# A change to a kernel

A Trainium2 kernel in raw Bass. Each change is traced through the code before it is run; then its result is given, and at the end why.

## The inputs

From the reference program:

~~~python
kernel_name = 'mk_flamingo_gated_d1_seqx_r8_33a254'
~~~

The reference program's inputs, by name, type and shape:

~~~text
x: float32 [16, 128, 256]
ctx_2048: float32 [16, 128, 256]
g_xattn: float32 [1]
g_ffn: float32 [1]
L0_xattn_ssm_kernel: float32 [16, 256]
L0_xattn_D: float32 [16]
L0_ffn_Wg: float32 [256, 8]
L0_ffn_W1: float32 [8, 256, 352]
L0_ffn_W3: float32 [8, 256, 352]
L0_ffn_W2: float32 [8, 352, 256]
L0_ffn_sw1: float32 [256, 352]
L0_ffn_sw3: float32 [256, 352]
L0_ffn_sw2: float32 [352, 256]
~~~

## The kernel

This version passes the check below. Parts that the changes do not touch are left out, as marked.

~~~python
from contextlib import ExitStack
import concourse.bass as bass
from concourse import mybir
F32 = mybir.dt.float32
F32R = mybir.dt.float32r
I32 = mybir.dt.int32
ALU = mybir.AluOpType
ACT = mybir.ActivationFunctionType
AX_X = mybir.AxisListType.X
P = 128
B, CH, L = 16, 128, 256
DH = 8
H = CH // DH
BLK = L // P
NG = 4
GB = B // NG
PL = BLK * GB
NPL = 36
KVH = NPL * PL
QPL = 12
CW = QPL * PL
E, HID, CAP = 8, 352, B * CH // 8
KPAD = L + P - 1
HC = (0, 128, HID - 128)
AGAIN = 2 * 128 - HC[2]
GUW, DW = 2 * 2 * HID, 3 * L
ROW = L + 2
EPS = 1e-5
UNITS = H // 2
CONV = NG * UNITS
XRING, BRING = 3, 3
F0_SLOT = 17
OUT_OF_RANGE = 4096.0
SHARED_USES = 31
SLOTS = F0_SLOT + SHARED_USES
SPLIT_SLOT = 12
SETS = 5
WIDE_USES = CONV + 2 - F0_SLOT
SGS = 3
LAG = 1
PRODS = 2
KVQ = 4 * KVH
KVRING = 5
TERMS = 4
STEPS = {
    "ln1_stats": 0, "ln1_scale": 1, "ln1_apply": 2, "turn_q": 4,
    "residual": 2, "ln2_stats": 3, "ln2_scale": 4, "ln2_apply": 5, "turn_xT": 6, "logits": 7,
    "exp": 7, "places": 9, "gate": 9, "scatter": 10,
}
PREPARING = ("ln1_stats", "ln1_scale", "ln1_apply", "turn_q")
def due(step, s):
    g, late = divmod(s - STEPS[step], UNITS)
    g += 1 if step in PREPARING else -1
    low = 1 if step in PREPARING else 0
    return g if late == 0 and low <= g < NG else -1
def kv_due(s):
    g, u = divmod(s, UNITS)
    return (g + 1, u // 2) if u % 2 == 0 and g + 1 < NG else (-1, 0)
def transposing_uses():
    uses = [("q", 0, 0), ("q", 0, 1)]
    for s in range(SLOTS):
        for what, step, parts in (("r", "residual", 2), ("q", "turn_q", 2), ("xT", "turn_xT", 2),
                                  ("logits", "logits", 1), ("pos", "places", 1)):
            if due(step, s) >= 0:
                uses += [(what, due(step, s), k) for k in range(parts)]
    uses += [("xe", e, 0) for e in range(E)]
    return uses
TP = transposing_uses()
TP_AT = {use: n for n, use in enumerate(TP)}
BY_ACT = {"q": True, "xT": False, "xe": True, "r": False, "logits": False, "pos": False}
def feed_forward_uses():
    uses = []
    for n in range(16):
        uses += [("gu", n, 0), ("gu", n, 1)]
        if n > 0:
            uses += [("y", n - 1, 0)]
        uses += [("gu", n, 2)]
    return uses + [("y", 15, 0)]
FU = feed_forward_uses()
FU_AT = {use: n for n, use in enumerate(FU)}
GU_SEQ = [use for use in FU if use[0] == "gu"]
GU_NUM = {use: n for n, use in enumerate(GU_SEQ)}
def build(nc, x, ctxt, kpad, skip_d, g_x, g_f, wg, w1, w3, w2, sw1, sw3, sw2, out):
    xd = nc.dram_tensor("xd_scratch", (E * CAP, ROW), F32, kind="Internal").ap()
    base = nc.dram_tensor("base_scratch", (B * CH, L), F32, kind="Internal").ap()
    out_rows = out.rearrange("b c l -> (b c) l")
    with ExitStack() as ctx:
        def sb(name, shape, dt=F32):
            return ctx.enter_context(nc.sbuf_tensor(name, shape, dt))
        def sem(name):
            return ctx.enter_context(nc.semaphore(name))
# ... lines 92 to 95 left out
        half = sb("half", [P, 2, H * TERMS * 64])
        xn = sb("xn", [P, GB, L])
        xrow = sb("xrow", [P, 2, GB, ROW])
        xTh = sb("xTh", [P, 2, 2, GB * P], F32R)
        xTl = sb("xTl", [P, 2, 2, GB * P], F32R)
        wg_sb = sb("wg_sb", [P, 2, E])
        wgh = sb("wgh", [P, 2, E], F32R)
        wgl = sb("wgl", [P, 2, E], F32R)
        w_gu = sb("w_gu", [P, 2, GUW])
        w_d = sb("w_d", [P, 3, DW])
        wh_gu = sb("wh_gu", [P, GUW], F32R)
        wl_gu = sb("wl_gu", [P, GUW], F32R)
        qr = sb("qr", [P, 2, H * QPL * PL])
        prod = sb("prod", [P, PRODS, 2 * 512])
        xeT = sb("xeT", [P, 2, 2, CAP])
        sg = sb("sg", [P, SGS, 256])
        hT = sb("hT", [P, 2, 3, 256])
        stats = sb("stats", [P, GB, 6])
        mv = sb("mv", [P, GB, 2])
        veps = sb("veps", [P, GB])
        mneg = sb("mneg", [P, GB])
        rstd = sb("rstd", [P, GB])
        nbias = sb("nbias", [P, GB])
        mhalf = sb("mhalf", [P, GB])
        ident = sb("ident", [P, P])
# ... lines 121 to 143 left out
        after, o = kv, 0
        xe = after[:, o:o + XRING * 2 * ROW].rearrange("p (i t n) -> p i t n", i=XRING, t=2)
        o += XRING * 2 * ROW
        bg = after[:, o:o + BRING * 2 * L].rearrange("p (i t n) -> p i t n", i=BRING, t=2)
        o += BRING * 2 * L
        fin = after[:, o:o + 4 * L].rearrange("p (i t n) -> p i t n", i=2, t=2)
        after = half[:, :, :].rearrange("p i n -> p (i n)")
        gu_set = [w_gu[:, 0, :], w_gu[:, 1, :]]
        down_set = [w_d[:, 0, :], w_d[:, 1, :]]
        shared_down = w_d[:, 2, :]
        for i in range(SETS - 2):
            o = i * (GUW + DW)
            gu_set.append(after[:, o:o + GUW])
            down_set.append(after[:, o + GUW:o + GUW + DW])
        tok = sb("tok", [P, E, 2], I32)
        tv = sb("tv", [P, 2])
        z = [ctx.enter_context(nc.psum_tensor(f"z{i}", [P, 2, 512], F32)) for i in range(2)]
        fb = [ctx.enter_context(nc.psum_tensor(f"fb{i}", [P, 512], F32)) for i in range(2)]
        tp = [ctx.enter_context(nc.psum_tensor(f"tp{i}", [P, 512], F32)) for i in range(2)]
# ... lines 163 to 165 left out
        toep_in = [sem(f"toep_in{k}") for k in range(4)]
        small_in = sem("small_in")
        shared_gu_in = sem("shared_gu_in")
        shared_down_in = sem("shared_down_in")
        gu_in = [sem(f"gu_in{i}") for i in range(SETS)]
        down_in = [sem(f"down_in{i}") for i in range(SETS)]
        wg_high = sem("wg_high")
        wg_low = sem("wg_low")
        w_high = sem("w_high")
        w_low_dve = sem("w_low_dve")
        w_low_pool = sem("w_low_pool")
        xd_zeroed = sem("xd_zeroed")
        pool_consts = sem("pool_consts")
        dve_consts = sem("dve_consts")
# ... lines 180 to 192 left out
        tp_ready = sem("tp_ready")
        tp_free_act = sem("tp_free_act")
        tp_free_dve = sem("tp_free_dve")
        f_ready = sem("f_ready")
        silu_done = sem("silu_done")
        x_high = sem("x_high")
        f_free = sem("f_free")
# ... lines 200 to 213 left out
        def view(t, off, dims, parts=P):
            a = t[:]
            row = a.ap[0][0]
            return bass.AP(a.tensor, a.offset + off, [[row, parts], *dims])
        def tp_wait(eng, n):
            if n >= 2:
                by_act = BY_ACT[TP[n - 2][0]]
                count = sum(BY_ACT[TP[k][0]] == by_act for k in range(n - 1))
                eng.wait_ge(tp_free_act if by_act else tp_free_dve, count)
        def f_bank(n):
            if n < WIDE_USES:
                return fb[n % 2][:, :], n - 2
            m = n - WIDE_USES + WIDE_USES % 2
            k = m % 6
            bank = fb[k][:, :] if k < 2 else z[(k - 2) // 2][:, k % 2, :]
            if m < 2:
                return bank, n - 2
            return bank, (n - 6 if m >= 6 else None)
        def plain(ap):
            return ap.bitcast(F32)
        def turned_high(eng, n):
            eng.wait_ge(x_high, sum(use[0] == "xT" for use in TP[:n + 1]))
        def hidden_free(eng, blk):
            if blk >= 2:
                eng.wait_ge(f_ready, FU_AT[("y", blk - 2, 0)] + 1)
        norms = [("ln1", 0)]
        for s in range(SLOTS):
            norms += [(what, due(what + "_stats", s)) for what in ("ln1", "ln2") if due(what + "_stats", s) >= 0]
        NORM_AT = {what: n for n, what in enumerate(norms)}
        def norm_read(eng, n):
            what, g = norms[n]
            eng.wait_ge(xn_done if what == "ln1" else xrow_done, g + 1)
        def load_rows(sp, e):
            if e == 0:
                for i in range(2):
                    sp.wait_ge(scattered[i], 16 * B // 2)
            if e >= XRING:
                sp.wait_ge(tp_ready, TP_AT[("xe", e - XRING, 0)] + 1)
                sp.wait_ge(tok_done, e - XRING + 1)
                sp.wait_ge(f_free, FU_AT[("y", 8 + e - XRING, 0)] + 1)
            sp.dma_start(xe[:, e % XRING, :, :],
                         xd[e * CAP:(e + 1) * CAP, :].rearrange("(t p) n -> p t n", p=P)).then_inc(xe_in[e % XRING], 16)
        def kv_planes(g, c, o, a, dims_kv, dims_ct):
            return (view(kv, (4 * g + c) % KVRING * KVQ + o, [[KVH, 4], *dims_kv]),
                    view(ct, (g % 2) * H * CW + 4 * c * CW + a, [[CW, 4], *dims_ct]))
        def kv_products(eng, g, c, first, done):
            n = 4 - first
            dst, left = kv_planes(g, c, 64 * first, 0, [[64, n], [1, 64]], [[0, n], [1, 64]])
            _, right = kv_planes(g, c, 0, PL * first, [], [[PL, n], [1, 64]])
            eng.tensor_tensor(dst, left, right, ALU.mult)
            dst, left = kv_planes(g, c, 256, 0, [[1, 32]], [[1, 32]])
            _, right = kv_planes(g, c, 0, 32, [], [[1, 32]])
            eng.tensor_tensor(dst, left, right, ALU.mult).then_inc(done, 1)
        def kv_place_free(eng, g, c):
            eng.wait_ge(ctx_in[g], 16)
            if 4 * g + c >= KVRING:
                eng.wait_ge(z_ready, 2 * (4 * g + c - KVRING) + 2)
        def multiply(eng, s, src, zc, stride):
            g, u = divmod(s, UNITS)
            q0 = (g % 2) * H * CW + 2 * u * CW
            p0 = (s % PRODS) * 1024
            def mul(o, zo, qo, od, zd, qd):
                return eng.tensor_tensor(view(prod, p0 + o, [[512, 2], *od]), view(src, zc + zo, [[stride, 2], *zd]),
                                         view(qr, q0 + qo, [[CW, 2], *qd]), ALU.mult)
            mul(0, 0, 0, [[64, 4], [1, 64]], [[64, 4], [1, 64]], [[PL, 4], [1, 64]])
            mul(256, 256, 32, [[32, 2], [1, 32]], [[0, 2], [1, 32]], [[32, 2], [1, 32]])
            mul(320 + 8, 64, 0, [[72, 2], [1, 64]], [[64, 2], [1, 64]], [[0, 2], [1, 64]])
            mul(448 + 24, 192, 0, [[1, 40]], [[1, 40]], [[1, 40]])
            return mul(320, 192 + 40, 40, [[72, 3], [1, 8]], [[8, 3], [1, 8]], [[8, 3], [1, 8]])
        block = ctx.enter_context(nc.Block())
        @block.sync
        def _(sp):
            def load_ctx(g):
                if g >= 2:
                    sp.wait_ge(kv_pool, 4 * (g - 2) + 3)
                    sp.wait_ge(kv_square, 4 * (g - 2) + 3)
                    if g == 2:
                        sp.wait_ge(kv_dve, 1)
                sp.dma_start(ct[:, g % 2, :], ctxt[g]).then_inc(ctx_in[g], 16)
            def load_x(g):
                sp.dma_start(x_sb[:, GB * g:GB * (g + 1), :],
                             x[GB * g:GB * (g + 1)].rearrange("b c l -> c b l")).then_inc(x_in[g], 16)
            def load_toeplitz(k):
                src = bass.AP(kpad.tensor, kpad.offset + 4 * k * KPAD, [[1, P], [KPAD, 4], [1, L]])
                sp.dma_start(toep[:, 4 * k:4 * k + 4, :], src).then_inc(toep_in[k], 16)
            def load_gu(dst, a1, a3, done):
                for m, a in ((0, a1), (1, a3)):
                    sp.dma_start(dst[:, m * 2 * HID:(m + 1) * 2 * HID].rearrange("p (k n) -> p k n", k=2),
                                 a.rearrange("(k p) n -> p k n", p=P)).then_inc(done, 16)
            def load_down(dst, a2, done):
                sp.dma_start(dst[:, 0:2 * L].rearrange("p (k n) -> p k n", k=2),
                             a2[0:256, :].rearrange("(k p) n -> p k n", p=P)).then_inc(done, 16)
                sp.dma_start(dst[AGAIN:P, 2 * L:3 * L], a2[256:HID, :]).then_inc(done, 16)
            def load_expert(e):
                if e == 0:
                    sp.wait_ge(w_low_dve, 1)
                    sp.wait_ge(w_low_pool, 1)
                if e == 2:
                    sp.wait_ge(tp_ready, TP_AT[("r", NG - 1, 1)] + 1)
                    sp.wait_ge(pool_consts, 7)
                if e >= SETS:
                    sp.wait_ge(f_ready, FU_AT[("y", 8 + e - SETS, 0)] + 1)
                load_gu(gu_set[e % SETS], w1[e], w3[e], gu_in[e % SETS])
                load_down(down_set[e % SETS], w2[e], down_in[e % SETS])
# ... lines 318 to 323 left out
            sp.dma_start(gates[:, 1:2], bass.AP(g_f.tensor, g_f.offset, [[0, P], [1, 1]])).then_inc(small_in, 16)
            sp.dma_start(wg_sb[:, :, :], wg.rearrange("(k p) e -> p k e", p=P)).then_inc(small_in, 16)
            for k in range(1, 4):
                load_toeplitz(k)
            load_ctx(1)
            load_x(1)
            load_gu(gu_set[0], sw1, sw3, shared_gu_in)
            load_down(shared_down, sw2, shared_down_in)
            load_x(2)
            load_x(3)
            load_ctx(2)
            sp.wait_ge(dve_consts, 5)
            xd_flat = xd.rearrange("(p q r) n -> q p (r n)", p=P, q=4)
# ... lines 337 to 341 left out
            for n in range(8):
                sp.wait_ge(f_free, FU_AT[("y", n, 0)] + 1)
                for dst in (out, base.rearrange("(b c) l -> b c l", c=CH)):
                    sp.dma_start(dst[2 * n:2 * n + 2].rearrange("b c l -> c b l"),
# ... lines 346 to 358 left out
        def _(pool):
            linked = [0]
            def chain(ins):
                linked[0] += 1
                ins.then_inc(plink, 1)
                pool.wait_ge(plink, linked[0])
            def scale_and_bias(n):
                pool.wait_ge(stats_done, n + 1)
                if n >= 1:
                    norm_read(pool, n - 1)
                chain(pool.tensor_tensor(rstd[:, :], veps[:, :], mhalf[:, :], ALU.pow))
                pool.tensor_tensor(nbias[:, :], mneg[:, :], rstd[:, :], ALU.mult).then_inc(rstd_done, 1)
# ... lines 371 to 388 left out
            def add_halves(s):
                g, u = divmod(s, UNITS)
                pool.wait_ge(prods, s + 1)
                if g >= 2 and u == 0:
                    pool.wait_ge(tp_ready, TP_AT[("r", g - 2, 1)] + 1)
                o = (s % PRODS) * 1024
                first, second = (view(prod, o + i * 256, [[64, TERMS], [512, 2], [1, 64]]) for i in range(2))
                pool.tensor_tensor(view(half, (g % 2) * H * 256 + 2 * u * 64, [[H * 64, TERMS], [64, 2], [1, 64]]),
                                   first, second, ALU.add).then_inc(halved, 1)
            def split_up():
                pool.wait_ge(w_high, 1)
                up = slice(2 * HID, 4 * HID)
                pool.tensor_tensor(wl_gu[:, up], gu_set[0][:, up], plain(wh_gu[:, up]),
                                   ALU.subtract).then_inc(w_low_pool, 1)
            for s in range(SLOTS):
                for what in ("ln1", "ln2"):
                    if due(what + "_scale", s) >= 0:
                        scale_and_bias(NORM_AT[(what, due(what + "_scale", s))])
                if LAG <= s < CONV + LAG:
# ... lines 408 to 412 left out
                if s == CONV + 3:
                    pool.wait_ge(z_ready, CONV)
                    pool.memset(bg[:, :, :, :], 0.0).then_inc(pool_consts, 1)
                    pool.wait_ge(tp_ready, TP_AT[("r", NG - 1, 1)] + 1)
                    for i in range(2, SETS):
                        last = pool.memset(down_set[i][0:AGAIN, 2 * L:3 * L], 0.0)
# ... lines 419 to 437 left out
            def gather(e):
                pool.wait_ge(tok_done, e + 1)
                if e == 0:
                    pool.wait_ge(base_stored, 16 * 16)
                    pool.wait_ge(pool_consts, 7)
                if e >= BRING:
                    pool.wait_ge(f_free, FU_AT[("y", 8 + e - BRING, 0)] + 1)
                for t in range(2):
                    pool.indirect_dma_start(
                        out=bg[:, e % BRING, t, :], out_offset=None, in_=base,
                        in_offset=bass.IndirectOffsetOnAxis(ap=tok[:, e, t:t + 1], axis=0),
                        bounds_check=B * CH - 1, oob_is_err=False).then_inc(gathered[e % BRING], 16)
# ... lines 450 to 460 left out
        def _(act):
            def normalise(n, dst, free):
                what, g = norms[n]
                act.wait_ge(rstd_done, n + 1)
                free()
                for b in range(GB):
                    last = act.activation(dst(b), x_sb[:, GB * g + b, :], ACT.Identity,
                                          bias=nbias[:, b:b + 1], scale=rstd[:, b:b + 1])
                last.then_inc(xn_done if what == "ln1" else xrow_done, 1)
            def norm1(g):
                def free():
                    if g >= 1:
                        act.wait_ge(tp_ready, TP_AT[("q", g - 1, 1)] + 1)
                normalise(NORM_AT[("ln1", g)], lambda b: xn[:, b, :], free)
            def norm2(g):
                def free():
                    if g == 1:
                        act.wait_ge(xd_zeroed, 16 * 4)
                    if g >= 2:
                        act.wait_ge(scattered[g % 2], 16 * GB)
                normalise(NORM_AT[("ln2", g)], lambda b: xrow[:, g % 2, b, 0:L], free)
            def squares(g, c):
                kv_place_free(act, g, c)
                dst, src = kv_planes(g, c, 0, 0, [[1, 64]], [[1, 64]])
                act.activation(dst, src, ACT.Square).then_inc(kv_square, 1)
            def q_copy(g):
                o = (g % 2) * H * QPL * PL
                if g >= 2:
                    act.wait_ge(prods, UNITS * (g - 1))
                for k in range(BLK):
                    n = TP_AT[("q", g, k)]
                    act.wait_ge(tp_ready, n + 1)
                    act.activation(view(qr, o + GB * k, [[QPL * PL, H], [PL, DH], [1, GB]]),
                                   view(tp[n % 2], 0, [[DH, H], [1, DH], [P, GB]]),
                                   ACT.Copy).then_inc(tp_free_act, 1)
                act.wait_ge(tp_free_act, sum(BY_ACT[k[0]] for k in TP[:TP_AT[("q", g, 1)] + 1]))
                act.activation(view(qr, o + DH * PL, [[QPL * PL, H], [1, 4 * PL]]),
                               view(qr, o, [[QPL * PL, H], [1, 4 * PL]]), ACT.Copy).then_inc(q_done, 1)
            def xT_high(g):
                if g >= 2:
                    act.wait_ge(f_ready, FU_AT[("gu", 2 * (g - 2) + 1, 2)] + 1)
                for k in range(2):
                    n = TP_AT[("xT", g, k)]
                    act.wait_ge(tp_ready, n + 1)
                    act.activation(xTh[:, g % 2, k, :], tp[n % 2][:, :], ACT.Copy).then_inc(x_high, 1)
            def exponentials(g):
                act.wait_ge(shifted, g + 1)
                if g >= 1:
                    act.wait_ge(gate_done, g)
                act.activation(ex[:, :, :], sh[:, :, :], ACT.Exp).then_inc(exp_done, 1)
            def silu(n):
                kind, blk, c = FU[n]
                if kind != "gu":
                    return
                k = GU_NUM[FU[n]]
                act.wait_ge(f_ready, n + 1)
                if k >= SGS:
                    act.wait_ge(f_free, FU_AT[GU_SEQ[k - SGS]] + 1)
                bank, _ = f_bank(n)
                act.activation(sg[:, k % SGS, :], bank[:, 0:256], ACT.Silu).then_inc(silu_done, 1)
            def xe_copy(e):
                n = TP_AT[("xe", e, 0)]
                act.wait_ge(tp_ready, n + 1)
                if e >= 2:
                    act.wait_ge(f_ready, FU_AT[("gu", 8 + e - 2, 2)] + 1)
                act.activation(xeT[:, e % 2, :, :], tp[n % 2][:, :].rearrange("p (k n) -> p k n", k=2),
                               ACT.Copy).then_inc(tp_free_act, 1)
            def weights_high():
                act.wait_ge(shared_gu_in, 32)
                act.activation(wh_gu[:, :], gu_set[0], ACT.Copy).then_inc(w_high, 1)
            act.wait_ge(small_in, 16 * 4)
            act.activation(tg[:, :], gates[:, :], ACT.Tanh).then_inc(tanh_done, 1)
            act.activation(wgh[:, :, :], wg_sb[:, :, :], ACT.Copy).then_inc(wg_high, 1)
            norm1(0)
            for c in range(1, 4):
                squares(0, c)
            q_copy(0)
            for s in range(SLOTS):
                if s >= F0_SLOT:
                    silu(s - F0_SLOT)
                if kv_due(s)[0] >= 0:
                    squares(*kv_due(s))
                if due("ln1_apply", s) >= 0:
                    norm1(due("ln1_apply", s))
                if due("turn_q", s) >= 0:
                    q_copy(due("turn_q", s))
# ... lines 547 to 561 left out
        def _(dve):
            linked = [0]
            def chain(ins):
                linked[0] += 1
                ins.then_inc(link, 1)
                dve.wait_ge(link, linked[0])
            def norm_stats(n):
                what, g = norms[n]
                if n >= 1:
                    dve.wait_ge(rstd_done, n)
                for b in range(GB):
                    ins = dve.bn_stats(stats[:, b, :], x_sb[:, GB * g + b, :])
                chain(ins)
                for b in range(GB):
                    ins = dve.bn_aggr(mv[:, b, :], stats[:, b, :])
                chain(ins)
                dve.tensor_scalar(veps[:, :], mv[:, :, 1], EPS, None, ALU.add)
                dve.tensor_scalar(mneg[:, :], mv[:, :, 0], -1.0, None, ALU.mult).then_inc(stats_done, 1)
            def products(s):
                dve.wait_ge(z_ready, s + 1)
                dve.wait_ge(q_done, s // UNITS + 1)
                if s >= PRODS:
                    dve.wait_ge(halved, s - PRODS + 1)
                multiply(dve, s, z[s % 2], 0, 512).then_inc(prods, 1)
            def first_residual(g):
                for k in range(2):
                    n = TP_AT[("r", g, k)]
                    dve.wait_ge(tp_ready, n + 1)
                    if g == 0 and k == 0:
                        dve.wait_ge(tanh_done, 1)
                    xb = x_sb[:, GB * g + 2 * k:GB * g + 2 * k + 2, :].rearrange("p b l -> p (b l)")
                    ins = dve.scalar_tensor_tensor(out=xb, in0=tp[n % 2][:, :], scalar=tg[:, 0:1], in1=xb,
                                                   op0=ALU.mult, op1=ALU.add)
                    ins.then_inc(tp_free_dve, 1)
                dve.wait_ge(tp_free_dve, sum(not BY_ACT[k[0]] for k in TP[:n + 1]))
            def bcast(t):
                return view(t, 0, [[1, GB], [0, E]])
            def choose(g):
# ... lines 600 to 620 left out
                dve.wait_ge(onehot, g + 1)
            def gate(g):
                dve.wait_ge(exp_done, g + 1)
                chain(dve.tensor_reduce(se[:, :], ex[:, :, :], AX_X, ALU.add))
                chain(dve.reciprocal(gp[:, :], se[:, :]))
                if g == 1:
                    dve.wait_ge(xd_zeroed, 16 * 4)
                if g >= 2:
                    dve.wait_ge(scattered[g % 2], 16 * GB)
                dve.tensor_scalar(xrow[:, g % 2, :, L], gp[:, :], tg[:, 1:2], None,
                                  ALU.mult).then_inc(gate_done, 1)
            def slot_of_token(g):
                n = TP_AT[("pos", g, 0)]
                pos = view(tp[n % 2], 0, [[E, GB], [1, E]])
                dve.wait_ge(tp_ready, n + 1)
                chain(dve.tensor_scalar(t1[:, :, :], pos, float(CAP), OUT_OF_RANGE, ALU.is_ge, ALU.mult))
                ins = dve.tensor_tensor(t2[:, :, :], pos, t1[:, :, :], ALU.add)
                ins.then_inc(tp_free_dve, 1)
                dve.wait_ge(tp_free_dve, sum(not BY_ACT[k[0]] for k in TP[:n + 1]))
                chain(dve.tensor_tensor(t3[:, :, :], t2[:, :, :], ebase[:, :, :], ALU.add))
                chain(dve.tensor_tensor(t2[:, :, :], t3[:, :, :], oh[:, GB * g:GB * (g + 1), :], ALU.mult))
                chain(dve.tensor_reduce(slotf[:, :], t2[:, :, :], AX_X, ALU.add))
                dve.tensor_copy(dest[:, GB * g:GB * (g + 1)], slotf[:, :]).then_inc(dest_done, 1)
            def feed_forward(n):
                kind, blk, c = FU[n]
                bank, _ = f_bank(n)
                if kind == "gu":
                    k = GU_NUM[FU[n]]
                    dve.wait_ge(silu_done, k + 1)
                    hidden_free(dve, blk)
                    dve.tensor_tensor(hT[:, blk % 2, c, :], bank[:, 256:512], sg[:, k % SGS, :],
                                      ALU.mult).then_inc(f_free, 1)
                elif blk < 8:
                    dve.wait_ge(f_ready, n + 1)
                    xb = x_sb[:, 2 * blk:2 * blk + 2, :].rearrange("p b l -> p (b l)")
                    dve.scalar_tensor_tensor(out=xb, in0=bank, scalar=tg[:, 1:2], in1=xb,
                                             op0=ALU.mult, op1=ALU.add).then_inc(f_free, 1)
                else:
                    e = blk - 8
                    dve.wait_ge(f_ready, n + 1)
                    dve.wait_ge(gathered[e % BRING], 32 * (e // BRING + 1))
                    if e >= 2:
                        dve.wait_ge(stored[e % 2], 32 * (e // 2))
                    for t in range(2):
                        ins = dve.scalar_tensor_tensor(
                            out=fin[:, e % 2, t, :], in0=bank[:, t * L:(t + 1) * L],
                            scalar=xe[:, e % XRING, t, L:L + 1], in1=bg[:, e % BRING, t, :],
                            op0=ALU.mult, op1=ALU.add)
                    ins.then_inc(f_free, 1)
            def turned_low(g, k):
                n = TP_AT[("xT", g, k)]
                turned_high(dve, n)
                dve.tensor_tensor(xTl[:, g % 2, k, :], tp[n % 2][:, :], plain(xTh[:, g % 2, k, :]),
                                  ALU.subtract).then_inc(tp_free_dve, 1)
            def weights_low():
                dve.wait_ge(w_high, 1)
                gate_cols = slice(0, 2 * HID)
                dve.tensor_tensor(wl_gu[:, gate_cols], gu_set[0][:, gate_cols], plain(wh_gu[:, gate_cols]),
                                  ALU.subtract).then_inc(w_low_dve, 1)
            def tokens_of_slots(e):
                dve.wait_ge(xe_in[e % XRING], 16 * (e // XRING + 1))
                v = xe[:, e % XRING, :, L + 1]
                chain(dve.tensor_scalar(tv[:, :], v, 0.0, OUT_OF_RANGE, ALU.is_equal, ALU.mult))
                ins = dve.scalar_tensor_tensor(out=tok[:, e, :], in0=tv[:, :], scalar=-1.0, in1=v,
                                               op0=ALU.add, op1=ALU.add)
                ins.then_inc(tok_done, 1)
                dve.wait_ge(tok_done, e + 1)
            dve.memset(mhalf[:, :], -0.5).then_inc(dve_consts, 1)
            dve.memset(ones[:, :], 1.0).then_inc(dve_consts, 1)
            dve.memset(zeros, 0.0).then_inc(dve_consts, 1)
            dve.memset(acc[:, 0, :], 0.0).then_inc(dve_consts, 1)
            dve.memset(w_d[0:AGAIN, :, 2 * L:3 * L], 0.0).then_inc(dve_consts, 1)
            dve.wait_ge(dve_consts, 5)
            def add_skip(k):
                dve.wait_ge(toep_in[k], 16)
                for h in range(4 * k, 4 * k + 4):
                    dve.scalar_tensor_tensor(out=toep[:, h, 0:P], in0=anti[:, :], scalar=d_bc[:, h:h + 1],
                                             in1=toep[:, h, 0:P], op0=ALU.mult, op1=ALU.add).then_inc(diag_added, 1)
            dve.wait_ge(ctx_first, 16)
            kv_products(dve, 0, 0, 0, kv_dve)
            dve.wait_ge(x_in[0], 16)
            norm_stats(0)
            dve.wait_ge(small_in, 16 * 4)
            dve.wait_ge(pool_consts, 2)
            for k in range(4):
                add_skip(k)
            dve.wait_ge(wg_high, 1)
            dve.tensor_tensor(wgl[:, :, :], wg_sb[:, :, :], plain(wgh[:, :, :]), ALU.subtract).then_inc(wg_low, 1)
            for s in range(SLOTS):
                if s < CONV:
                    products(s)
                if s >= F0_SLOT:
                    feed_forward(s - F0_SLOT)
                if due("residual", s) >= 0:
                    first_residual(due("residual", s))
                if due("ln1_stats", s) >= 0:
                    dve.wait_ge(x_in[due("ln1_stats", s)], 16)
                    norm_stats(NORM_AT[("ln1", due("ln1_stats", s))])
                if due("ln2_stats", s) >= 0:
# ... lines 720 to 738 left out
        def _(pe):
            def convolve(s):
                g, u = divmod(s, UNITS)
                c = u // 2
                if g == 0 and c == 0:
                    pe.wait_ge(kv_dve, 1)
                else:
                    pe.wait_ge(kv_pool, 4 * g + c)
                    pe.wait_ge(kv_square, 4 * g + c)
                if g == 0:
                    pe.wait_ge(diag_added, 2 * u + 2)
                if s >= 2:
                    pe.wait_ge(prods, s - 1)
                for k in range(2):
                    h = 2 * u + k
                    o = (4 * g + c) % KVRING * KVQ + h % 4 * KVH
                    pe.matmul(view(z[s % 2], k * 512 + GB, [[PL, NPL], [1, GB]]), toep[:, h, P:2 * P],
                              view(kv, o, [[PL, NPL], [1, GB]]), start=True, stop=False,
                              skip_group_check=True)
                    mm = pe.matmul(z[s % 2][:, k, 0:KVH], toep[:, h, 0:P], view(kv, o, [[1, KVH]]),
                                   start=False, stop=True, skip_group_check=True)
                mm.then_inc(z_ready, 1)
            def turn_q(g):
                pe.wait_ge(xn_done, g + 1)
                for k in range(BLK):
                    n = TP_AT[("q", g, k)]
                    tp_wait(pe, n)
                    for b in range(GB):
                        mm = pe.transpose(tp[n % 2][:, b * P:(b + 1) * P], xn[:, b, k * P:(k + 1) * P], ident[:, :])
                    mm.then_inc(tp_ready, 1)
            def turn_r(g):
                pe.wait_ge(halved, UNITS * (g + 1))
                for k in range(2):
                    n = TP_AT[("r", g, k)]
                    tp_wait(pe, n)
                    for j in range(2 * BLK):
                        b, blk = 2 * k + j // BLK, j % BLK
                        for t in range(TERMS):
                            src = view(half, ((g % 2) * TERMS + t) * H * 64 + blk * GB + b, [[PL, CH]])
                            mm = pe.matmul(tp[n % 2][:, j * P:(j + 1) * P], src, ident[:, :], is_transpose=True,
                                           start=(t == 0), stop=(t == TERMS - 1))
                    mm.then_inc(tp_ready, 1)
            def turn_xT(g):
                pe.wait_ge(xrow_done, g + 1)
                for k in range(2):
                    n = TP_AT[("xT", g, k)]
                    tp_wait(pe, n)
                    for b in range(GB):
                        mm = pe.transpose(tp[n % 2][:, b * P:(b + 1) * P],
                                          xrow[:, g % 2, b, k * P:(k + 1) * P], ident[:, :])
                    mm.then_inc(tp_ready, 1)
            def wait_xT(g):
                pe.wait_ge(tp_free_dve, sum(not BY_ACT[k[0]] for k in TP[:TP_AT[("xT", g, 1)] + 1]))
            def logits(g):
                n = TP_AT[("logits", g, 0)]
                tp_wait(pe, n)
                wait_xT(g)
                if g == 0:
                    pe.wait_ge(wg_low, 1)
                for b in range(GB):
                    for k in range(2):
                        for j, (xt, wt) in enumerate(((xTh, wgh), (xTh, wgl), (xTl, wgh))):
                            mm = pe.matmul(tp[n % 2][:, b * E:(b + 1) * E], xt[:, g % 2, k, b * P:(b + 1) * P],
                                           wt[:, k, :], start=(k == 0 and j == 0), stop=(k == 1 and j == 2))
                mm.then_inc(tp_ready, 1)
            def places(g):
                n = TP_AT[("pos", g, 0)]
                tp_wait(pe, n)
                pe.wait_ge(onehot, g + 1)
                if g == 0:
                    pe.wait_ge(pool_consts, 3)
                o = tp[n % 2][:, 0:GB * E]
                pe.matmul(o, tri[:, :], oh[:, GB * g:GB * (g + 1), :].rearrange("p b e -> p (b e)"),
                          start=True, stop=False)
                pe.matmul(o, ones[:, :], acc[:, GB * g:GB * (g + 1), :].rearrange("p b e -> p (b e)"),
                          start=False, stop=True).then_inc(tp_ready, 1)
            def feed_forward(n):
                kind, blk, c = FU[n]
                bank, before = f_bank(n)
                if before is None:
                    pe.wait_ge(prods, CONV)
                elif before >= 0:
                    pe.wait_ge(f_free, before + 1)
                e = blk - 8
                if kind == "gu" and e < 0:
                    if c == 0:
                        wait_xT(blk // 2)
                        pe.wait_ge(w_low_dve, 1)
                        pe.wait_ge(w_low_pool, 1)
                    first = (blk % 2) * 256
                    for m in range(2):
                        for k in range(2):
                            col = (m * 2 + k) * HID + HC[c]
                            for j, (wt, xt) in enumerate(((wh_gu, xTh), (wl_gu, xTh), (wh_gu, xTl))):
                                mm = pe.matmul(bank[:, m * 256:(m + 1) * 256], wt[:, col:col + P],
                                               xt[:, blk // 2 % 2, k, first:first + 256],
                                               start=(k == 0 and j == 0), stop=(k == 1 and j == 2))
                    mm.then_inc(f_ready, 1)
                elif kind == "gu":
                    if c == 0:
                        pe.wait_ge(tp_free_act, sum(BY_ACT[k[0]] for k in TP[:TP_AT[("xe", e, 0)] + 1]))
                        pe.wait_ge(gu_in[e % SETS], 32 * (e // SETS + 1))
                    for m in range(2):
                        for k in range(2):
                            col = (m * 2 + k) * HID + HC[c]
                            mm = pe.matmul(bank[:, m * 256:(m + 1) * 256], gu_set[e % SETS][:, col:col + P],
                                           xeT[:, e % 2, k, :], start=(k == 0), stop=(k == 1))
                    mm.then_inc(f_ready, 1)
                else:
                    pe.wait_ge(f_free, FU_AT[("gu", blk, 2)] + 1)
                    if e < 0:
                        pe.wait_ge(shared_down_in, 32)
                    else:
                        pe.wait_ge(down_in[e % SETS], 32 * (e // SETS + 1))
                    down = shared_down if e < 0 else down_set[e % SETS]
                    for t in range(2):
                        for c in range(3):
                            mm = pe.matmul(bank[:, t * L:(t + 1) * L], hT[:, blk % 2, c, t * P:(t + 1) * P],
                                           down[:, c * L:(c + 1) * L], start=(c == 0), stop=(c == 2))
                    mm.then_inc(f_ready, 1)
            def turn_xe(e):
                n = TP_AT[("xe", e, 0)]
                tp_wait(pe, n)
                pe.wait_ge(xe_in[e % XRING], 16 * (e // XRING + 1))
                for k in range(2):
                    for t in range(2):
                        mm = pe.transpose(tp[n % 2][:, k * CAP + t * P:k * CAP + (t + 1) * P],
                                          xe[:, e % XRING, t, k * P:(k + 1) * P], ident[:, :])
                mm.then_inc(tp_ready, 1)
            pe.wait_ge(pool_consts, 1)
            convolve(0)
            turn_q(0)
            for s in range(SLOTS):
                if 1 <= s < CONV:
                    convolve(s)
                if s >= F0_SLOT:
                    feed_forward(s - F0_SLOT)
                for step, work in (("residual", turn_r), ("turn_q", turn_q), ("turn_xT", turn_xT),
                                   ("logits", logits), ("places", places)):
                    if due(step, s) >= 0:
                        work(due(step, s))
            turn_xe(0)
            for n in range(SHARED_USES, len(FU)):
# ... lines 882 to 899 left out
def kernel(**inputs):
    import concourse.bacc as bacc
    from concourse.bass_utils import run_bass_kernel_spmd
    nc = bacc.Bacc("TRN2", target_bir_lowering=False, num_devices=1)
    arrays = lay_out(inputs)
    args = [nc.dram_tensor(name, v.shape, F32, kind="ExternalInput").ap() for name, v in arrays.items()]
    out = nc.dram_tensor("out", (B, CH, L), F32, kind="ExternalOutput").ap()
    build(nc, *args, out)
    r = run_bass_kernel_spmd(nc, [arrays], core_ids=[0])
    return r.results[0]["out"]
~~~

## The check

Each version is built for the chip and then run in the instruction-level simulator with its race detector on. The run must end, and the outputs must be finite and agree with the reference within bounds. A version can fail by a data race, a semaphore race, a deadlock, NaN or inf, wrong values, a read of memory that it has not written, or a refusal by the build. The simulator fills memory that was never written with NaN and refuses most reads of bytes that still belong to an earlier tile. The race detector takes semaphore waits and drains, with what follows from them, as order. Queue order serves between TensorE's matmuls and transposes, except in the row-tile case below; on another engine it does not order a compute instruction's write after an earlier compute instruction's read, whatever the distance. It also counts as data races, when nothing orders them, two engines on one PSUM bank and 32-partition quadrant, reads included; two matmuls from different row tiles of one tiling mode into one bank and quadrant; and two Pool instructions in which different Q7 cores both read or both write the same 16 partitions, the cores being counted from each operand's start partition. A wait on an engine's compute instruction covers its earlier compute instructions. Most reads of SBUF or PSUM bytes last written under another tensor's name are refused, padding included.

## Change 1, to the kernel above

~~~diff
--- before.py
+++ after.py
@@ -25,27 +25,26 @@
 AGAIN = 2 * 128 - HC[2]
 GUW, DW = 2 * 2 * HID, 3 * L
 ROW = L + 2
+HP = 3 * 128
+SHW = 2 * 2 * HP
 EPS = 1e-5
 UNITS = H // 2
 CONV = NG * UNITS
 XRING, BRING = 3, 3
-F0_SLOT = 17
 OUT_OF_RANGE = 4096.0
-SHARED_USES = 31
-SLOTS = F0_SLOT + SHARED_USES
 SPLIT_SLOT = 12
 SETS = 5
-WIDE_USES = CONV + 2 - F0_SLOT
 SGS = 3
 LAG = 1
 PRODS = 2
 KVQ = 4 * KVH
 KVRING = 5
+REST_SLOT = 21
 TERMS = 4
 STEPS = {
     "ln1_stats": 0, "ln1_scale": 1, "ln1_apply": 2, "turn_q": 4,
-    "residual": 2, "ln2_stats": 3, "ln2_scale": 4, "ln2_apply": 5, "turn_xT": 6, "logits": 7,
-    "exp": 7, "places": 9, "gate": 9, "scatter": 10,
+    "residual": 2, "ln2_stats": 3, "ln2_scale": 4, "ln2_apply": 5, "turn_xT": 6, "logits": 9,
+    "exp": 9, "places": 10, "gate": 10, "scatter": 11,
 }
 PREPARING = ("ln1_stats", "ln1_scale", "ln1_apply", "turn_q")
 def due(step, s):
@@ -56,6 +55,39 @@
 def kv_due(s):
     g, u = divmod(s, UNITS)
     return (g + 1, u // 2) if u % 2 == 0 and g + 1 < NG else (-1, 0)
+def shared_uses():
+    first = {8 * g + 15 + i: ("gu", 2 * g + i, 2) for g in range(NG) for i in range(2)}
+    rest = []
+    for g in range(NG):
+        m, n = 2 * g, 2 * g + 1
+        rest += [("gu", m, 0), ("gu", m, 1), ("gu", n, 0), ("y", m, 0), ("gu", n, 1), ("y", n, 0)]
+    at, s = {}, min(first)
+    while rest or s <= max(first):
+        if s in first:
+            at[s] = first[s]
+        elif s >= REST_SLOT:
+            at[s] = rest.pop(0)
+        s += 1
+    return at
+SHARED_AT = shared_uses()
+SLOTS = max(SHARED_AT) + 1
+def expert_uses():
+    uses = []
+    for n in range(8, 16):
+        uses += [("gu", n, 0), ("gu", n, 1)]
+        if n > 8:
+            uses += [("y", n - 1, 0)]
+        uses += [("gu", n, 2)]
+    return uses + [("y", 15, 0)]
+FU = [SHARED_AT[s] for s in sorted(SHARED_AT)]
+SHARED_USES = len(FU)
+WIDE_USES = sum(s < CONV + 2 for s in SHARED_AT)
+FU += expert_uses()
+FU_AT = {use: n for n, use in enumerate(FU)}
+GU_SEQ = [use for use in FU if use[0] == "gu"]
+GU_NUM = {use: n for n, use in enumerate(GU_SEQ)}
+def gu_last(blk):
+    return max(FU_AT[("gu", blk, c)] for c in range(3))
 def transposing_uses():
     uses = [("q", 0, 0), ("q", 0, 1)]
     for s in range(SLOTS):
@@ -68,18 +100,6 @@
 TP = transposing_uses()
 TP_AT = {use: n for n, use in enumerate(TP)}
 BY_ACT = {"q": True, "xT": False, "xe": True, "r": False, "logits": False, "pos": False}
-def feed_forward_uses():
-    uses = []
-    for n in range(16):
-        uses += [("gu", n, 0), ("gu", n, 1)]
-        if n > 0:
-            uses += [("y", n - 1, 0)]
-        uses += [("gu", n, 2)]
-    return uses + [("y", 15, 0)]
-FU = feed_forward_uses()
-FU_AT = {use: n for n, use in enumerate(FU)}
-GU_SEQ = [use for use in FU if use[0] == "gu"]
-GU_NUM = {use: n for n, use in enumerate(GU_SEQ)}
 def build(nc, x, ctxt, kpad, skip_d, g_x, g_f, wg, w1, w3, w2, sw1, sw3, sw2, out):
     xd = nc.dram_tensor("xd_scratch", (E * CAP, ROW), F32, kind="Internal").ap()
     base = nc.dram_tensor("base_scratch", (B * CH, L), F32, kind="Internal").ap()
@@ -99,17 +119,17 @@
         xTh = sb("xTh", [P, 2, 2, GB * P], F32R)
         xTl = sb("xTl", [P, 2, 2, GB * P], F32R)
         wg_sb = sb("wg_sb", [P, 2, E])
-        wgh = sb("wgh", [P, 2, E], F32R)
-        wgl = sb("wgl", [P, 2, E], F32R)
-        w_gu = sb("w_gu", [P, 2, GUW])
+        w_gu = sb("w_gu", [P, 2, SHW])
         w_d = sb("w_d", [P, 3, DW])
-        wh_gu = sb("wh_gu", [P, GUW], F32R)
-        wl_gu = sb("wl_gu", [P, GUW], F32R)
+        wh_gu = sb("wh_gu", [P, SHW], F32R)
+        wl_gu = sb("wl_gu", [P, SHW], F32R)
         qr = sb("qr", [P, 2, H * QPL * PL])
         prod = sb("prod", [P, PRODS, 2 * 512])
         xeT = sb("xeT", [P, 2, 2, CAP])
         sg = sb("sg", [P, SGS, 256])
-        hT = sb("hT", [P, 2, 3, 256])
+        hT = sb("hT", [P, 2, 2, 256])
+        hL = sb("hL", [P, 4, 256])
+        lgT = sb("lgT", [E, 2 * 256])
         stats = sb("stats", [P, GB, 6])
         mv = sb("mv", [P, GB, 2])
         veps = sb("veps", [P, GB])
@@ -148,7 +168,8 @@
         o += BRING * 2 * L
         fin = after[:, o:o + 4 * L].rearrange("p (i t n) -> p i t n", i=2, t=2)
         after = half[:, :, :].rearrange("p i n -> p (i n)")
-        gu_set = [w_gu[:, 0, :], w_gu[:, 1, :]]
+        shared_gu = w_gu[:, 0, :]
+        gu_set = [w_gu[:, 0, 0:GUW], w_gu[:, 1, 0:GUW]]
         down_set = [w_d[:, 0, :], w_d[:, 1, :]]
         shared_down = w_d[:, 2, :]
         for i in range(SETS - 2):
@@ -169,8 +190,8 @@
         shared_down_in = sem("shared_down_in")
         gu_in = [sem(f"gu_in{i}") for i in range(SETS)]
         down_in = [sem(f"down_in{i}") for i in range(SETS)]
-        wg_high = sem("wg_high")
-        wg_low = sem("wg_low")
+        router_placed = sem("router_placed")
+        lg_copied = sem("lg_copied")
         w_high = sem("w_high")
         w_low_dve = sem("w_low_dve")
         w_low_pool = sem("w_low_pool")
@@ -233,9 +254,12 @@
             return ap.bitcast(F32)
         def turned_high(eng, n):
             eng.wait_ge(x_high, sum(use[0] == "xT" for use in TP[:n + 1]))
-        def hidden_free(eng, blk):
-            if blk >= 2:
-                eng.wait_ge(f_ready, FU_AT[("y", blk - 2, 0)] + 1)
+        def hidden(blk, c):
+            return hL[:, blk % 4, :] if c == 2 else hT[:, blk % 2, c, :]
+        def hidden_free(eng, blk, c):
+            before = blk - (4 if c == 2 else 2)
+            if before >= 0:
+                eng.wait_ge(f_ready, FU_AT[("y", before, 0)] + 1)
         norms = [("ln1", 0)]
         for s in range(SLOTS):
             norms += [(what, due(what + "_stats", s)) for what in ("ln1", "ln2") if due(what + "_stats", s) >= 0]
@@ -300,6 +324,12 @@
                 for m, a in ((0, a1), (1, a3)):
                     sp.dma_start(dst[:, m * 2 * HID:(m + 1) * 2 * HID].rearrange("p (k n) -> p k n", k=2),
                                  a.rearrange("(k p) n -> p k n", p=P)).then_inc(done, 16)
+            def load_shared_gu():
+                raw = shared_gu.rearrange("p (m k n) -> p m k n", m=2, k=2)
+                for m, a in ((0, sw1), (1, sw3)):
+                    w = a.rearrange("(k p) n -> p k n", p=P)
+                    sp.dma_start(raw[:, m, :, 0:2 * P], w[:, :, 0:2 * P]).then_inc(shared_gu_in, 16)
+                    sp.dma_start(raw[:, m, :, 2 * P + AGAIN:HP], w[:, :, 2 * P:HID]).then_inc(shared_gu_in, 16)
             def load_down(dst, a2, done):
                 sp.dma_start(dst[:, 0:2 * L].rearrange("p (k n) -> p k n", k=2),
                              a2[0:256, :].rearrange("(k p) n -> p k n", p=P)).then_inc(done, 16)
@@ -327,7 +357,7 @@
                 load_toeplitz(k)
             load_ctx(1)
             load_x(1)
-            load_gu(gu_set[0], sw1, sw3, shared_gu_in)
+            load_shared_gu()
             load_down(shared_down, sw2, shared_down_in)
             load_x(2)
             load_x(3)
@@ -397,8 +427,8 @@
                                    first, second, ALU.add).then_inc(halved, 1)
             def split_up():
                 pool.wait_ge(w_high, 1)
-                up = slice(2 * HID, 4 * HID)
-                pool.tensor_tensor(wl_gu[:, up], gu_set[0][:, up], plain(wh_gu[:, up]),
+                up = slice(2 * HP, 4 * HP)
+                pool.tensor_tensor(wl_gu[:, up], shared_gu[:, up], plain(wh_gu[:, up]),
                                    ALU.subtract).then_inc(w_low_pool, 1)
             for s in range(SLOTS):
                 for what in ("ln1", "ln2"):
@@ -498,7 +528,7 @@
                                view(qr, o, [[QPL * PL, H], [1, 4 * PL]]), ACT.Copy).then_inc(q_done, 1)
             def xT_high(g):
                 if g >= 2:
-                    act.wait_ge(f_ready, FU_AT[("gu", 2 * (g - 2) + 1, 2)] + 1)
+                    act.wait_ge(f_ready, gu_last(2 * (g - 2) + 1) + 1)
                 for k in range(2):
                     n = TP_AT[("xT", g, k)]
                     act.wait_ge(tp_ready, n + 1)
@@ -517,6 +547,11 @@
                 if k >= SGS:
                     act.wait_ge(f_free, FU_AT[GU_SEQ[k - SGS]] + 1)
                 bank, _ = f_bank(n)
+                if blk < 8 and c == 2:
+                    if blk >= 2:
+                        act.wait_ge(tp_ready, TP_AT[("logits", blk // 2 - 1, 0)] + 1)
+                    act.activation(lgT[:, blk % 2 * 256:(blk % 2 + 1) * 256], bank[0:E, 0:256],
+                                   ACT.Copy).then_inc(lg_copied, 1)
                 act.activation(sg[:, k % SGS, :], bank[:, 0:256], ACT.Silu).then_inc(silu_done, 1)
             def xe_copy(e):
                 n = TP_AT[("xe", e, 0)]
@@ -526,18 +561,18 @@
                 act.activation(xeT[:, e % 2, :, :], tp[n % 2][:, :].rearrange("p (k n) -> p k n", k=2),
                                ACT.Copy).then_inc(tp_free_act, 1)
             def weights_high():
-                act.wait_ge(shared_gu_in, 32)
-                act.activation(wh_gu[:, :], gu_set[0], ACT.Copy).then_inc(w_high, 1)
+                act.wait_ge(shared_gu_in, 64)
+                act.wait_ge(router_placed, 1)
+                act.activation(wh_gu[:, :], shared_gu, ACT.Copy).then_inc(w_high, 1)
             act.wait_ge(small_in, 16 * 4)
             act.activation(tg[:, :], gates[:, :], ACT.Tanh).then_inc(tanh_done, 1)
-            act.activation(wgh[:, :, :], wg_sb[:, :, :], ACT.Copy).then_inc(wg_high, 1)
             norm1(0)
             for c in range(1, 4):
                 squares(0, c)
             q_copy(0)
             for s in range(SLOTS):
-                if s >= F0_SLOT:
-                    silu(s - F0_SLOT)
+                if s in SHARED_AT:
+                    silu(FU_AT[SHARED_AT[s]])
                 if kv_due(s)[0] >= 0:
                     squares(*kv_due(s))
                 if due("ln1_apply", s) >= 0:
@@ -647,8 +682,8 @@
                 if kind == "gu":
                     k = GU_NUM[FU[n]]
                     dve.wait_ge(silu_done, k + 1)
-                    hidden_free(dve, blk)
-                    dve.tensor_tensor(hT[:, blk % 2, c, :], bank[:, 256:512], sg[:, k % SGS, :],
+                    hidden_free(dve, blk, c)
+                    dve.tensor_tensor(hidden(blk, c), bank[:, 256:512], sg[:, k % SGS, :],
                                       ALU.mult).then_inc(f_free, 1)
                 elif blk < 8:
                     dve.wait_ge(f_ready, n + 1)
@@ -674,8 +709,8 @@
                                   ALU.subtract).then_inc(tp_free_dve, 1)
             def weights_low():
                 dve.wait_ge(w_high, 1)
-                gate_cols = slice(0, 2 * HID)
-                dve.tensor_tensor(wl_gu[:, gate_cols], gu_set[0][:, gate_cols], plain(wh_gu[:, gate_cols]),
+                gate_cols = slice(0, 2 * HP)
+                dve.tensor_tensor(wl_gu[:, gate_cols], shared_gu[:, gate_cols], plain(wh_gu[:, gate_cols]),
                                   ALU.subtract).then_inc(w_low_dve, 1)
             def tokens_of_slots(e):
                 dve.wait_ge(xe_in[e % XRING], 16 * (e // XRING + 1))
@@ -690,6 +725,8 @@
             dve.memset(zeros, 0.0).then_inc(dve_consts, 1)
             dve.memset(acc[:, 0, :], 0.0).then_inc(dve_consts, 1)
             dve.memset(w_d[0:AGAIN, :, 2 * L:3 * L], 0.0).then_inc(dve_consts, 1)
+            pads = shared_gu.rearrange("p (m n) -> p m n", m=4)[:, :, 2 * P:2 * P + AGAIN]
+            chain(dve.memset(pads, 0.0))
             dve.wait_ge(dve_consts, 5)
             def add_skip(k):
                 dve.wait_ge(toep_in[k], 16)
@@ -704,13 +741,12 @@
             dve.wait_ge(pool_consts, 2)
             for k in range(4):
                 add_skip(k)
-            dve.wait_ge(wg_high, 1)
-            dve.tensor_tensor(wgl[:, :, :], wg_sb[:, :, :], plain(wgh[:, :, :]), ALU.subtract).then_inc(wg_low, 1)
+            dve.tensor_copy(pads[:, 0:2, 0:E], wg_sb[:, :, :]).then_inc(router_placed, 1)
             for s in range(SLOTS):
                 if s < CONV:
                     products(s)
-                if s >= F0_SLOT:
-                    feed_forward(s - F0_SLOT)
+                if s in SHARED_AT:
+                    feed_forward(FU_AT[SHARED_AT[s]])
                 if due("residual", s) >= 0:
                     first_residual(due("residual", s))
                 if due("ln1_stats", s) >= 0:
@@ -792,14 +828,9 @@
             def logits(g):
                 n = TP_AT[("logits", g, 0)]
                 tp_wait(pe, n)
-                wait_xT(g)
-                if g == 0:
-                    pe.wait_ge(wg_low, 1)
+                pe.wait_ge(lg_copied, 2 * (g + 1))
                 for b in range(GB):
-                    for k in range(2):
-                        for j, (xt, wt) in enumerate(((xTh, wgh), (xTh, wgl), (xTl, wgh))):
-                            mm = pe.matmul(tp[n % 2][:, b * E:(b + 1) * E], xt[:, g % 2, k, b * P:(b + 1) * P],
-                                           wt[:, k, :], start=(k == 0 and j == 0), stop=(k == 1 and j == 2))
+                    mm = pe.transpose(tp[n % 2][:, b * E:(b + 1) * E], lgT[:, b * P:(b + 1) * P], ident[0:E, 0:E])
                 mm.then_inc(tp_ready, 1)
             def places(g):
                 n = TP_AT[("pos", g, 0)]
@@ -821,14 +852,14 @@
                     pe.wait_ge(f_free, before + 1)
                 e = blk - 8
                 if kind == "gu" and e < 0:
-                    if c == 0:
+                    if c == 2:
                         wait_xT(blk // 2)
                         pe.wait_ge(w_low_dve, 1)
                         pe.wait_ge(w_low_pool, 1)
                     first = (blk % 2) * 256
                     for m in range(2):
                         for k in range(2):
-                            col = (m * 2 + k) * HID + HC[c]
+                            col = (m * 2 + k) * HP + c * P
                             for j, (wt, xt) in enumerate(((wh_gu, xTh), (wl_gu, xTh), (wh_gu, xTl))):
                                 mm = pe.matmul(bank[:, m * 256:(m + 1) * 256], wt[:, col:col + P],
                                                xt[:, blk // 2 % 2, k, first:first + 256],
@@ -845,7 +876,7 @@
                                            xeT[:, e % 2, k, :], start=(k == 0), stop=(k == 1))
                     mm.then_inc(f_ready, 1)
                 else:
-                    pe.wait_ge(f_free, FU_AT[("gu", blk, 2)] + 1)
+                    pe.wait_ge(f_free, gu_last(blk) + 1)
                     if e < 0:
                         pe.wait_ge(shared_down_in, 32)
                     else:
@@ -853,7 +884,7 @@
                     down = shared_down if e < 0 else down_set[e % SETS]
                     for t in range(2):
                         for c in range(3):
-                            mm = pe.matmul(bank[:, t * L:(t + 1) * L], hT[:, blk % 2, c, t * P:(t + 1) * P],
+                            mm = pe.matmul(bank[:, t * L:(t + 1) * L], hidden(blk, c)[:, t * P:(t + 1) * P],
                                            down[:, c * L:(c + 1) * L], start=(c == 0), stop=(c == 2))
                     mm.then_inc(f_ready, 1)
             def turn_xe(e):
@@ -871,8 +902,8 @@
             for s in range(SLOTS):
                 if 1 <= s < CONV:
                     convolve(s)
-                if s >= F0_SLOT:
-                    feed_forward(s - F0_SLOT)
+                if s in SHARED_AT:
+                    feed_forward(FU_AT[SHARED_AT[s]])
                 for step, work in (("residual", turn_r), ("turn_q", turn_q), ("turn_xT", turn_xT),
                                    ("logits", logits), ("places", places)):
                     if due(step, s) >= 0:
~~~

### Trace

1. The diff in order.
- Constants: `HP`=384, `SHW`=1536, `REST_SLOT`=21. `logits`/`exp` move from 7 to 9, `places`/`gate` to 10, `scatter` to 11.
- `shared_uses`, `expert_uses`, `gu_last`: new order for `FU`, and for the banks fb and z through `f_bank`.
- Buffers: `wgh`, `wgl` removed. `w_gu`, `wh_gu`, `wl_gu` widened, `hT` narrowed, `hL` and `lgT` added.
- Semaphores: `wg_high`, `wg_low` removed; `router_placed`, `lg_copied` added; `shared_gu_in` now counts four DMAs.
- `hidden`, `hidden_free`: per-chunk rings. `load_shared_gu`, `split_up`, `weights_low`: padded layout.
- `xT_high`, `silu`, `weights_high`: new waits and the `lgT` copy.
- DVE: `pads` memset and router copy.
- PE: `logits` becomes transposes, `wait_xT` sits at c==2, and `y` waits on `gu_last`.

2. Schedule. `first` holds slots 15,16,23,24,31,32,39,40. The 24 rest uses take 21,22, 25-30, 33-38, 41-50. Hence `SLOTS`=51 and `SHARED_USES`=32, with y7 now inside the shared part. By slot: gu(0,0)21, gu(0,1)22, gu(1,0)25, y0 26, gu(1,1)27, y1 28, gu(2,0)29, gu(2,1)30, gu(3,0)33, y2 34, gu(3,1)35, y3 36, gu(4,0)37, gu(4,1)38, gu(5,0)41, y4 42, gu(5,1)43, y5 44, then 45-50. Every engine uses the same map.

3. Banks. `WIDE_USES` counts slots below 34: 2+13=15. Use 14 takes fb[0]. Use 15 has m=1, so fb[1], waiting for 13. Uses 16-19 take z and wait `prods` 32; use 16 is at slot 35, after products(31). Use 20 takes fb[0] and waits for 14; use 21 takes fb[1] and waits for 15. The parity joins correctly.

4. Shared weights. `AGAIN`=32. The DMAs write columns 0:256 and 288:384 of each 384 block, and 384-288=96=352-256. The pads 256:288 come from `chain(dve.memset(pads, 0.0))`. `shared_gu_in` reaches 4×16=64, as waited. DMA and memset bytes are disjoint. The router copy fills blocks 0 and 1 of m*2+k, which are gate with k=0 and 1, matching `wg_sb[:, k, :]`; DVE has already waited `small_in`. The memset precedes the copy through `link`, and `dve_consts` still totals 5.

5. Does anything read a pad too early? ACT waits `router_placed` and 64 before the full `wh_gu` copy; both subtractions wait `w_high`. Their ranges 0:768 and 768:1536 cover `wl_gu`. Expert 0's load into `w_gu[:, 0, 0:GUW]` waits both low semaphores. Nothing does.

6. Values. For c==2 the output rows 0..7 of the gate half hold the router product, and rows 8..31 are zero. The up pads are zero, so the hidden rows 0..31 are zero. `w_d[0:AGAIN, ...]` is zero as well. Rows 32..127 are hidden 256..351 against down rows 256..351. The logits use the same three F32R products (high·high, low weight·high, high·low x) as the removed code. Copying and transposing them adds no change of scheme.

7. Removed waits: `wait_xT` in `logits`, `wg_low` and `wg_high`. The new `logits` reads only `lgT` and `ident`, and waits `lg_copied` 2(g+1). The copies come in slots 15/16, 23/24, 31/32, 39/40, and logits run at 17, 25, 33, 41. ACT never needs logits(g) before copying for g: blk 2 at slot 23 waits logits(0) from 17, so there is no cycle. That wait also orders the overwrite of `lgT` after PE's read.

8. Transpose operands: in [8,128], identity [8,8], out [128,8], all fp32, partitions from 0. Four b write separate columns and nothing accumulates. The block halves 0:256 and 256:512 are b=0,1 and b=2,3. All K=8 operands start at partition 0, one row tile; earlier contents of the tp bank are released through `tp_wait`. Legal.

9. `TP` order by slot: xT0 at 14, logits0 at 17, r1 and pos0 at 18, q3 at 20, xT1 at 22. PE issues r, q, xT, logits, pos within a slot, as the list does. With indices r1=11,12 and pos0=13, r1 k=1 waits for logits0 (10) and pos0 waits for 11. DVE frees 11 in `first_residual`, called early in slot 18. Can `places(0)` and residual(1) lock? Not with the position step after the residual, but that call and `choose` are among the left-out DVE lines; residual is printed first.

10. Slot 15 is sharper. PE waits `wait_xT(0)` in gu(0,2); DVE blocks in its own feed_forward of slot 15 for `silu_done`. So `turned_low(0)` must be issued by slot 14, and ACT's `xT_high(0)` too, since silu opens slot 15. Their call sites are left out. If keyed on turn_xT (slot 14), both precede; if keyed on logits, they would come at 17 and lock. The printed lines do not show it. The low-weight split belongs to `SPLIT_SLOT`=12 by name, before 15; its call is left out too.

11. xTh/xTl reuse. xT2 at slot 30 waits gu_last(1)=gu(1,1) at 27; xT3 at 38 waits gu(3,1) at 35. Both precede on PE, and `turned_low` follows `x_high`. Later gu(m,0) needs no wait because gu(m,2) waited earlier on PE.

12. Hidden rings. hL: gu(4,2) at 31 waits y0 at 26, gu(5,2) at 32 waits y1 at 28, gu(6,2) at 39 waits y2 at 34, gu(7,2) at 40 waits y3 at 36. hT: gu(2,0) at 29 waits y0, gu(4,0) at 37 waits y2, gu(8,0) waits y6 at 48. In the expert part gu(10,0) follows y8. `pe.wait_ge(f_free, gu_last(blk) + 1)` covers all chunks, the early c==2 included.

13. ACT/DVE bank access. The `lgT` copy and Silu are consecutive on ACT; DVE reads the bank after `silu_done`, which covers the copy, and PE returns only after `f_free`. The sg ring waits for a use three gu uses back, always earlier.

14. In-place x_sb: y0 at 26 against norm2(0) at 13; y6 at 48 against norm2(3) at 37. Order follows `xrow_done` through PE. xrow: norm2(2) at 29 waits scatter(0) at 19; norm2(3) at 37 waits scatter(1) at 27. exponentials(1) at 25 waits gate(0) at 18.

15. Space in bytes per partition. Growth: w_gu 1024, wh and wl 1024, hL 4096, lgT 2048, less hT 2048 and wgh/wgl 128, giving +6016. Known buffers: half 32768, xn 4096, xrow 8256, xTh/xTl 16384, w_gu 12288, w_d 9216, wh/wl 12288, qr 12288, prod 8192, xeT 4096, sg 3072, hT/hL/lgT 10240: 133184. By their indexing x_sb and toep take 32768, kv 23040 and ct 12288: 201280. The 128-wide constants and small tiles add about 4 to 5 KiB, near 206000 against about 208 KiB. It fits narrowly; the total cannot be closed because declarations are left out.

16. The expert tail: y7 no longer falls there. Left-out lines drive `turn_xe`, `gather` and `tokens_of_slots`; a trigger keyed on y7 would matter, but none is printed.

17. Weighing. No printed line yields a fault. The riskiest new access is PE's read of `lgT` and its overwrite, closed by `pe.wait_ge(lg_copied, 2 * (g + 1))` and the wait on the previous logits' `tp_ready`. The residual risks are a deadlock from unseen call sites and the narrow space. The forecast is that the version will pass.

Verdict before the run: it passes the check (chance of passing: 77 in 100).

### Result

The version passed the check. It also gave the right result on a Trainium2 chip.

## Why change 1 passed

A near version failed with a data race:

~~~text
PsumBankConflict: PSUM bank conflict (core 0): Activation READ(fb0) and the earlier DVE READ(fb0) both use PSUM bank 4, partitions 0-31, and nothing orders them: the earlier instruction is DVE instruction #151 and engine Activation is only synchronized with DVE instructions through #145.
Prior Instruction I-1085 : DVE TensorCopy wait:S[f_ready]>=1 out=[dt.float32@lgT_set:[[512, 8], [1, 256]]] in=[dt.float32@fb0_set:[[512, 8], [1, 256]]]  update:S[lg_copied]++1
Current Instruction I-626 : ACT Activation wait:S[f_ready]>=1 out=[dt.float32@sg_set:[[768, 128], [1, 256]]] in=[dt.float32@fb0_set:[[512, 128], [1, 256]], 0, 1, 0] func=ActivationFunctionType.Silu  update:S[silu_done]++1
~~~

From that version to this one:

~~~diff
--- before.py
+++ after.py
@@ -548,4 +548,9 @@
                     act.wait_ge(f_free, FU_AT[GU_SEQ[k - SGS]] + 1)
                 bank, _ = f_bank(n)
+                if blk < 8 and c == 2:
+                    if blk >= 2:
+                        act.wait_ge(tp_ready, TP_AT[("logits", blk // 2 - 1, 0)] + 1)
+                    act.activation(lgT[:, blk % 2 * 256:(blk % 2 + 1) * 256], bank[0:E, 0:256],
+                                   ACT.Copy).then_inc(lg_copied, 1)
                 act.activation(sg[:, k % SGS, :], bank[:, 0:256], ACT.Silu).then_inc(silu_done, 1)
             def xe_copy(e):
@@ -677,8 +682,4 @@
                 if kind == "gu":
                     k = GU_NUM[FU[n]]
-                    if blk < 8 and c == 2:
-                        dve.wait_ge(f_ready, n + 1)
-                        dve.tensor_copy(lgT[:, blk % 2 * 256:(blk % 2 + 1) * 256],
-                                        bank[0:E, 0:256]).then_inc(lg_copied, 1)
                     dve.wait_ge(silu_done, k + 1)
                     hidden_free(dve, blk, c)
~~~

The easiest place to break is the new reader of the feed-forward PSUM bank. In a shared `c == 2` use, `lgT` is copied from `bank[0:E, 0:256]`, while ACT's Silu reads `bank[:, 0:256]` and DVE's multiply reads `bank[:, 256:512]`.

The passing version puts the copy on ACT, immediately before the Silu. ACT's `f_ready` wait precedes both. DVE first touches the bank after `dve.wait_ge(silu_done, k + 1)`. The check takes a wait on a compute instruction to cover that engine's earlier compute instructions, so this wait covers the copy too. PE reuses the bank after `f_free`.

The near version had DVE do the copy behind only `f_ready`, before its `silu_done` wait. The message names that pair: DVE TensorCopy I-1085 and ACT Activation I-626, both reading fb0, PSUM bank 4, partitions 0-31. Both wait for `S[f_ready]>=1`, which orders each after PE but not against the other. ACT was synchronised only through DVE instruction #145; the copy is #151.

The deciding rule is in the message and in the Trainium skill's PSUM page: two engines on one bank and 32-partition quadrant need an order, reads included. Eight rows are enough to occupy the quadrant. The page reports a hardware error and mostly wrong data for colliding reads; the near version's chip behaviour is not run.

The trace in hindsight. The forecast was right. Step 13 decided it: the copy and Silu share ACT, and "DVE reads the bank after `silu_done`, which covers the copy". Step 17 ranked the `lgT` overwrite as riskiest; the run of the near version points at the bank. Steps 9, 10 and 16 rested on left-out call sites, and step 15 guessed at the small tiles. The pass settles that the build accepts the space and that no lock arises in the simulator; the chip result shows the kernel also ends correctly there.

To carry over. When a change adds a second reader of a PSUM bank, check that a wait orders it against every other engine's access to that bank and 32-partition quadrant, reads included; a shared wait on the producing matmul does not order the readers.
